# A change to a kernel

A Trainium2 kernel in raw Bass. Each change is traced through the code before it is run; then its result is given, and at the end why.

## The inputs

The reference program's inputs, by name, type and shape:

~~~text
L0_attn_x: float32 [32, 256, 128]
L0_attn_W_qkv: float32 [384, 128]
L0_attn_W_out: float32 [128, 128]
L0_ffn_wqkv: float32 [2, 128, 1536]
L0_ffn_q_scale: float32 [2, 64]
L0_ffn_k_scale: float32 [2, 64]
L0_ffn_wo: float32 [2, 512, 128]
L0_ffn_ln_g: float32 [2, 128]
L0_ffn_ln_b: float32 [2, 128]
L0_ffn_w1: float32 [2, 128, 682]
L0_ffn_b1: float32 [2, 682]
L0_ffn_w2: float32 [2, 341, 128]
L0_ffn_b2: float32 [2, 128]
~~~

## The kernel

This version passes the check below. Parts that the changes do not touch are left out, as marked.

~~~python
import numpy as np
from contextlib import ExitStack
import concourse.bass as bass
from concourse import mybir
F32 = mybir.dt.float32
F32R = mybir.dt.float32r
BF16 = mybir.dt.bfloat16
ALU = mybir.AluOpType
ACT = mybir.ActivationFunctionType
AX = mybir.AxisListType
SEQS, T, D = 32, 256, 128
TILES = T // 128
EPS = 1e-5
MASKED = -1e30
HA, DA = 16, 8
CHUNKS = HA // 4
SCALE_A = float(np.float32(1.0) / np.sqrt(np.float32(DA)))
HB, DB, WINDOW = 8, 64, 64
# ... lines 19 to 21 left out
HC = 114
DEPTH = 2
def live(seq):
    return not isinstance(seq, int) or 0 <= seq < SEQS
def count(seq, per_seq, unit=0):
    return seq * per_seq + unit + 1
# ... lines 28 to 32 left out
def build(nc, t, out):
    with ExitStack() as ctx:
        def sb(name, shape, dt=F32):
            return ctx.enter_context(nc.sbuf_tensor(name, shape, dt))
        quad = ctx.enter_context(nc.psum_tensor("quad", [128, 4, 512], F32))
        banks = [quad[:, i, :] for i in range(4)]
        banks += [ctx.enter_context(nc.psum_tensor(f"bank{i}", [128, 512], F32)) for i in range(4, 8)]
# ... lines 40 to 47 left out
        m["half_stats"] = sb("half_stats", [128, 2, SEQS * TILES, 6])
        window = window_buffers(nc, ctx)
        mlp = mlp_buffers(nc, ctx, window)
        constants(nc, ctx, t, window, mlp)
        with nc.Fori(0, DEPTH) as layer:
            window_stage(nc, t, m, quad, banks, window, layer)
# ... lines 54 to 72 stand in the diff
def attention_stage(nc, t, m, banks):
    xa, z, ident, identb, eps = (m[k] for k in ("xa", "z", "ident", "identb", "eps"))
    with ExitStack() as ctx:
        def sb(name, shape, dt=F32):
            return ctx.enter_context(nc.sbuf_tensor("a_" + name, shape, dt))
        def sem(name):
            return ctx.enter_context(nc.semaphore("a_" + name))
        w_qk = sb("w_qk", [128, 4, 128])
        w_v = sb("w_v", [128, 128])
# ... lines 82 to 84 left out
        mask_q = sb("mask_q", [128, 3 * 128])
# ... lines 86 to 89 left out
        ones = sb("ones", [128, 32])
# ... lines 91 to 100 left out
        rot_c = sb("rot_c", [128, 2, T])
        rot_s = sb("rot_s", [128, 2, T])
# ... lines 103 to 112 left out
        probs = sb("probs", [128, 8, 384])
        log_den = sb("log_den", [128, T])
        inv_den = sb("inv_den", [128, T])
        oT = sb("oT", [128, CHUNKS, T])
        bank_s, bank_p, bank_o, bank_m, bank_6, bank_7 = banks[0:2], banks[2:4], banks[4], banks[5], banks[6], banks[7]
# ... lines 118 to 132 left out
        z_set = sem("z_set")
        xT_mm = sem("xT_mm")
        xT_set = sem("xT_set")
        qk_mm = sem("qk_mm")
        swap_mm = sem("swap_mm")
        v_mm = sem("v_mm")
# ... lines 139 to 146 left out
        s_mm = sem("s_mm")
        max_set = sem("max_set")
        m_step = sem("m_step")
        mT_mm = sem("mT_mm")
        mT_set = sem("mT_set")
        p_mm = sem("p_mm")
# ... lines 153 to 156 left out
        o_mm = sem("o_mm")
# ... lines 158 to 160 left out
        out_mm = sem("out_mm")
        xa_set = sem("xa_set")
        dve_held, pe_held, pool_held = sem("dve_held"), sem("pe_held"), sem("pool_held")
# ... lines 164 to 173 left out
        def periods(eng, period):
            for p in range(-2, 4):
                period(p, p % 2)
            with eng.Fori(2, (SEQS - 2) // 2) as i:
                for par in range(2):
                    period(i * 2 + par, par)
            for p in range(SEQS - 2, SEQS + 2):
                period(p, p % 2)
# ... lines 182 to 230 left out
            def period(p, par):
                for k in range(16):
                    s, h = e_head(p, k)
                    if live(s):
                        mask(s, h)
                    if k == 15 and live(p - 2):
                        pool.wait_ge(rstd2_set, count(p - 2, 1))
                        norm_apply(p - 2, z[:, rows(p - 2), :], mean_var2, rstd2, z_centred, z_set)
                    if k == 11 and live(p + 2):
                        pool.wait_ge(rstd_set, count(p + 2, 1))
                        if live(p + 1):
                            pool.wait_ge(xT_mm, count(p + 1, 1))
                        norm_apply(p + 2, xn[:], mean_var, rstd, xn_centred, xn_set)
                    if k == 8:
                        add_rotated(p)
                    if k == 10:
                        low_part(p)
# ... lines 248 to 326 left out
            def weigh(s, c, par):
                pe.wait_ge(p_set, count(s, 16, 4 * c + 3))
                if c == 0:
                    pe.wait_ge(v_set, count(s, 1))
                if c > 0 or live(s - 1):
                    pe.wait_ge(oT_set, count(s, 4, c - 1))
                for half in range(2):
                    for kt in range(2):
                        for j in range(4):
                            h = 4 * c + j
                            lhs = v[par][:, kt, h, :] if half == 0 else ones[:]
                            dst = bank_o[32 * j:32 * j + 32, half * T + kt * 128:half * T + 256]
                            src = probs[:, h % 8, 0:256] if kt == 0 else probs[:, h % 8, 256:384]
                            last = nc.tensor.matmul(dst, lhs, src, start=(kt == 0), stop=(kt == 1), skip_group_check=True)
                last.then_inc(o_mm, 1)
# ... lines 342 to 479 left out
        def _(act):
# ... lines 481 to 496 left out
            def invert_den(s, c):
                act.wait_ge(o_mm, count(s, 4, c))
                if c > 0 or live(s - 1):
                    act.wait_ge(invd_set, count(s, 4, c - 1))
                nc.scalar.activation(log_den[:], bank_o[:, T:2 * T], ACT.Ln).then_inc(logd_set, 1)
                act.wait_ge(logd_set, count(s, 4, c))
                if c > 0 or live(s - 1):
                    act.wait_ge(oT_set, count(s, 4, c - 1))
                nc.scalar.activation(inv_den[:], log_den[:], ACT.Exp, scale=-1.0).then_inc(invd_set, 1)
# ... lines 506 to 512 left out
            def period(p, par):
# ... lines 514 to 547 left out
def window_stage(nc, t, m, quad, banks, w, layer):
    z, ident, identb = m["z"], m["ident"], m["identb"]
    bank_o, bank_m, bank_6, bank_7 = banks[4:8]
    partsT = bank_m[:, 0:T // 2].bitcast(BF16)
    g = w
    s_ = w["sems"]
    def count(seq, per_seq, unit=0):
        return (layer * SEQS + seq) * per_seq + unit + 1
    def periods(eng, period):
        for p in range(-2, 4):
            period(p, p % 2)
        with eng.Fori(2, (SEQS - 2) // 2) as i:
            for par in range(2):
                period(i * 2 + par, par)
        for p in range(SEQS - 2, SEQS + 2):
            period(p, p % 2)
    def rows(seq):
        return bass.ds(seq * TILES, TILES) if not isinstance(seq, int) else slice(seq * TILES, seq * TILES + TILES)
    UNITS = ("q heads 0-3", "k heads 0-3", "q heads 4-7", "k heads 4-7")
    with nc.Block() as block:
        @block.sync
# ... lines 569 to 574 stand in the diff
                pool.wait_ge(s_["rot"], count(s, 8, 2 * u + 1))
                if live(s - 1):
                    pool.wait_ge(s_["normed"], count(s - 1, 4, u))
                for half in range(2):
                    nc.gpsimd.tensor_tensor(g["unit"][u][:, half, :], g["rot_c"][u % 2][:, half, :],
                                            g["rot_s"][u % 2][:, 1 - half, :], ALU.add).then_inc(s_["summed"], 1)
            def period(p, par):
                if live(p + 2):
                    if live(p + 1):
                        pool.wait_ge(s_["hT_mm"], count(p + 1, 1))
                    pool.sem_inc(s_["pool_held"], 1)
                    nc.gpsimd.tensor_copy(g["z_in"][:], z[:, rows(p + 2), :]).then_inc(s_["z_in"], 1)
                if live(p + 1):
                    for u in (1, 2, 3):
                        add_halves(p + 1, u)
                if live(p + 2):
                    pool.wait_ge(s_["hT_hi"], count(p + 2, 1))
                    if live(p):
# ... lines 593 to 604 stand in the diff
        @block.tensor
        def _(pe):
            pe.wait_ge(s_["w_in"], 64 * (layer + 1))
            pe.wait_ge(s_["w_lo"], 2 * (layer + 1))
            def transpose_z(s):
                pe.wait_ge(s_["z_in"], count(s, 1))
# ... lines 611 to 617 left out
                    last = nc.tensor.transpose(bank_m[:, i * 128:(i + 1) * 128], g["z_in"][:, i, :], ident[:])
                last.then_inc(s_["hT_mm"], 1)
            def project_qk(s, u, par):
                if u == 0:
                    pe.wait_ge(s_["hT_lo"], count(s, 1))
                if u > 0 or live(s - 1):
                    pe.wait_ge(s_["rot"], count(s, 8, 2 * u - 1))
                for half in range(2):
                    dst, c = bank_6[:, half * T:(half + 1) * T], slice((2 * u + half) * 128, (2 * u + half + 1) * 128)
                    nc.tensor.matmul(dst, g["w_qk_hi"][:, c], g["hT_hi"][par][:], start=True, stop=False)
                    nc.tensor.matmul(dst, g["w_qk_hi"][:, c], g["hT_lo"][par][:], start=False, stop=False)
# ... lines 629 to 638 stand in the diff
                nc.tensor.matmul(bank_7[:], lo, g["w_v_hi"][:], start=False, stop=True).then_inc(s_["v_mm"], 1)
            def sum_squares(s):
                pe.wait_ge(s_["squares"], count(s, 4, 3))
                if live(s + 1):
                    pe.wait_ge(s_["hT_psum"], count(s + 1, 2, 1))
                else:
                    pe.wait_ge(s_["mT"], count(s - 2, 1))
                for half in range(2):
                    for u in range(4):
# ... lines 648 to 664 stand in the diff
            def score(s, group, par):
                pe.wait_ge(s_["normed"], count(s, 4, 2 * group + 1))
                if live(s - 2 + group):
                    pe.wait_ge(s_["p"], count(s - 2 + group, 2, 1 - group))
                elif group == 1 or live(s - 1):
                    pe.wait_ge(s_["max"], count(s - 1 + group, 4, 3 - 2 * group))
                for half in range(2):
                    q, k = strips(s, group, par, 0, half), strips(s, group, par, 1, half)
                    for j in range(4):
                        nc.tensor.matmul(quad[:, j, 0:128], q[j][:, 0:128], k[j][:, 0:128], start=(half == 0), stop=False,
                                         skip_group_check=True)
                    for j in range(4):
                        nc.tensor.matmul(quad[:, j, 128:320], q[j][:, 128:256], k[j][:, 64:256], start=False, stop=False,
                                         skip_group_check=True)
                for j in range(4):
                    last = nc.tensor.matmul(quad[:, j, 0:320], identb[:], g["mask_q"][:], start=False, stop=True,
                                            skip_group_check=True)
                last.then_inc(s_["s_mm"], 1)
            def score_t(s, group, par):
# ... lines 684 to 689 left out
                for half in range(2):
                    q, k = strips(s, group, par, 0, half), strips(s, group, par, 1, half)
                    for j in range(4):
                        nc.tensor.matmul(quad[:, j, 0:192], k[j][:, 0:128], q[j][:, 0:192], start=(half == 0), stop=False,
                                         skip_group_check=True)
                    for j in range(4):
                        nc.tensor.matmul(quad[:, j, 192:320], k[j][:, 128:256], q[j][:, 128:256], start=False, stop=False,
                                         skip_group_check=True)
                r = [slice(32 * j, 32 * j + 6) for j in range(4)]
                nm = g["neg_maxT"][par]
                for j in range(4):
                    nc.tensor.matmul(quad[:, j, 0:192], g["head_row"][r[j], group, :], nm[r[j], 0:192], start=False, stop=False,
                                     skip_group_check=True)
                for j in range(4):
                    nc.tensor.matmul(quad[:, j, 192:320], g["head_row"][r[j], group, :], nm[r[j], 128:256], start=False, stop=False,
                                     skip_group_check=True)
                for j in range(4):
# ... lines 707 to 728 stand in the diff
                    pe.wait_ge(s_["z_set"], count(s - 2, 1))
                elif live(s + 1):
                    pe.wait_ge(s_["ssq"], count(s + 1, 1))
                pe.sem_inc(s_["pe_held"], 1)
                for i in range(2):
# ... lines 734 to 740 stand in the diff
                    pe.wait_ge(s_["ssq"], count(s + 3, 1))
                elif live(s + 1):
                    pe.wait_ge(s_["mT"], count(s + 1, 1))
                elif live(s - 1):
                    pe.wait_ge(s_["z_set"], count(s - 1, 1))
                for c in range(4):
                    last = nc.tensor.matmul(bank_m[:, i * 128:(i + 1) * 128], g["oT"][par][:, c, i * 128:(i + 1) * 128],
                                            g["w_o"][:, c * D:(c + 1) * D], start=(c == 0), stop=(c == 3))
                last.then_inc(s_["out_mm"], 1)
            def period(p, par):
                if live(p):
# ... lines 752 to 767 stand in the diff
                    project_qk(p + 1, 3, 1 - par)
                if live(p):
                    project_v(p, 1, par)
                if live(p + 2):
# ... lines 772 to 775 left out
                    sum_squares(p + 1)
                if live(p - 1):
                    weigh(p - 1, 0, 1 - par)
                if live(p + 2):
# ... lines 780 to 788 stand in the diff
                if live(p + 2):
                    project_qk(p + 2, 1, par)
            periods(pe, period)
        @block.vector
        def _(dve):
            dve.wait_ge(s_["w_in"], 64 * (layer + 1))
            for side in range(2):
# ... lines 796 to 818 left out
                nc.vector.tensor_scalar(parts[:, :, :, 0:2], mx, -1.0, None, ALU.mult).then_inc(s_["cut"], 1)
# ... lines 820 to 825 left out
                nc.vector.tensor_copy(parts[:, :, :, 2:4], rest[0][:]).then_inc(s_["cut"], 1)
                dve.wait_ge(s_["cut"], count(s, 5, 2))
                nc.vector.tensor_tensor(rest[1][:], rest[0][:], parts[:, :, :, 2:4], ALU.subtract).then_inc(s_["cut"], 1)
                dve.wait_ge(s_["cut"], count(s, 5, 3))
                nc.vector.tensor_copy(parts[:, :, :, 4:6], rest[1][:]).then_inc(s_["cut"], 1)
# ... lines 831 to 835 left out
            def rotate(s, u):
                dve.wait_ge(s_["squares"], count(s, 4, u))
                if u >= 2 or live(s - 1):
                    dve.wait_ge(s_["summed"], 2 * count(s, 4, u - 2))
                src = bank_6[:].rearrange("p (a t) -> p a t", a=2)
                nc.vector.tensor_tensor(g["rot_c"][u % 2][:], src, g["tab_c"][:, u % 2], ALU.mult).then_inc(s_["rot"], 1)
                nc.vector.tensor_tensor(g["rot_s"][u % 2][:], src, g["tab_s"][:, u % 2], ALU.mult).then_inc(s_["rot"], 1)
            def clip_squares(s):
                dve.wait_ge(s_["ssq_mm"], count(s, 1))
                if live(s - 1):
# ... lines 846 to 865 stand in the diff
                                        bank_m[:, 0:T].rearrange("p (t d) -> p t d", d=D), ALU.add).then_inc(s_["z_set"], 1)
            def half_stats(s):
                dve.wait_ge(s_["z_set"], count(s, 1))
                dve.sem_inc(s_["dve_held"], 1)
                for i in range(TILES):
                    for half in range(2):
                        nc.vector.bn_stats(m["half_stats"][:, half, s * TILES + i, :],
                                           z[:, s * TILES + i, half * 64:half * 64 + 64]).then_inc(s_["half_stats"], 1)
            def period(p, par):
                if live(p + 1):
                    rotate(p + 1, 1)
                if live(p):
                    row_max(p, 0, par)
# ... lines 879 to 891 stand in the diff
                    rotate(p + 1, 3)
                if live(p):
                    row_max(p, 1, par)
                if live(p + 1):
                    clip_squares(p + 1)
                if live(p):
                    cut_max(p, par)
                if live(p - 1):
# ... lines 900 to 907 stand in the diff
                    add_out(p - 2)
            periods(dve, period)
            half_stats(SEQS - 1)
        @block.scalar
        def _(act):
            nc.scalar.preload_act_table_set("natural_log_exp_and_others")
            act.wait_ge(s_["w_in"], 64 * (layer + 1))
            for name in ("w_qk", "w_v"):
                nc.scalar.activation(g[name + "_hi"][:], g[name], ACT.Copy).then_inc(s_["w_hi"], 1)
# ... lines 917 to 932 stand in the diff
                if live(s - 1):
                    act.wait_ge(s_["ssq_mm"], count(s - 1, 1))
                elif u == 0:
                    act.wait_ge(s_["w_lo"], 2 * (layer + 1))
                nc.scalar.activation(g["sq"][u], bank_6[:].rearrange("p (a t) -> p a t", a=2), ACT.Square).then_inc(s_["squares"], 1)
            def invert_norms(s):
                act.wait_ge(s_["ssq"], count(s, 1))
                if live(s - 1):
                    act.wait_ge(s_["rnorm"], count(s - 1, 1))
# ... lines 942 to 953 stand in the diff
                    act.wait_ge(s_["hT_lo"], count(s - 1, 1))
                nc.scalar.activation(g["hT"][0:64, :], bank_m[0:64, 0:T], ACT.Copy).then_inc(s_["hT_psum"], 1)
                nc.scalar.activation(g["hT"][64:128, 1:T], bank_m[64:128, 0:T - 1], ACT.Copy).then_inc(s_["hT_psum"], 1)
            def high_hT(s, par):
                act.wait_ge(s_["hT_psum"], count(s, 2, 1))
                if live(s - 2):
                    act.wait_ge(s_["v_mm"], count(s - 2, 2, 1))
                nc.scalar.activation(g["hT_hi"][par][:], g["hT"][:], ACT.Copy).then_inc(s_["hT_hi"], 1)
# ... lines 962 to 980 stand in the diff
                    square(p + 1, 3)
                if live(p):
                    set_v(p, 1, par)
                if live(p + 2):
                    set_hT(p + 2)
                    high_hT(p + 2, par)
                if live(p - 1):
                    invert_den(p - 1, 0)
                if live(p + 1):
                    invert_norms(p + 1)
                if live(p + 2):
# ... lines 992 to 998 stand in the diff
        return ctx.enter_context(nc.sbuf_tensor("b_" + name, shape, dt))
# ... lines 1000 to 1029 stand in the diff
    z, xa, ident = m["z"], m["xa"], m["ident"]
    g = w
    s_ = w["sems"]
    N = SEQS * TILES
    stats, mv, rb, rb_next = m["half_stats"], g["mv"], g["rb"], g["rb_next"]
    def count(seq, per_seq, unit=0):
        return (layer * SEQS + seq) * per_seq + unit + 1
# ... lines 1037 to 1040 left out
    with nc.Block() as block:
# ... lines 1042 to 1060 left out
        def _(dve):
# ... lines 1062 to 1069 left out
            means, squares = (stats[:, :, :, i:6:3].rearrange("p h n e -> p n h e") for i in (1, 2))
# ... lines 1071 to 1100 left out
    def periods(eng, period):
        for p in range(-2, 4):
            period(p, p % 2)
        with eng.Fori(2, (SEQS - 2) // 2) as i:
            for par in range(2):
                period(i * 2 + par, par)
        for p in range(SEQS - 2, SEQS + 2):
            period(p, p % 2)
    bank_g, bank_a, bank_2 = banks[0:2], banks[2:4], banks[4:6]
    bank_t, bank_o = banks[6], banks[7]
    with nc.Block() as block:
        @block.gpsimd
        def _(pool):
            def period(p, par):
                if live(p + 1):
                    pool.wait_ge(s_["hT_hi"], count(p + 1, 1))
                    nc.gpsimd.tensor_tensor(g["hT_lo"][1 - par][:], g["hT"][1 - par][:], g["hT_hi"][1 - par][:].bitcast(F32),
                                            ALU.subtract).then_inc(s_["hT_lo"], 1)
                    pool.wait_ge(s_["xn"], count(p + 1, 4, 3))
                    nc.gpsimd.tensor_tensor(z[:, rows(p + 1), :], z[:, rows(p + 1), :],
                                            g["b_2"][:].unsqueeze(1).broadcast_to([128, TILES, D]), ALU.add).then_inc(s_["zb"], 1)
                if live(p - 2):
                    pool.wait_ge(s_["z_set"], count(p - 2, 1))
                    if live(p - 4):
                        pool.wait_ge(s_["stored"][par], landed(layer * SEQS + p - 4, par))
                    nc.gpsimd.tensor_tensor(g["res"][par][:], z[:, rows(p - 2), :], xa[:, rows(p - 2), :],
                                            ALU.add).then_inc(s_["res"], 1)
# ... lines 1128 to 1130 left out
            def period(p, par):
                if live(p - 2):
                    sp.wait_ge(s_["res"], count(p - 2, 1))
                    if live(p - 4):
                        sp.wait_ge(s_["stored"][par], landed(layer * SEQS + p - 4, par))
                    sp.sem_inc(s_["sp_held"], 1)
                    dst = out[bass.ds(p - 2, 1)] if not isinstance(p, int) else out[p - 2:p - 1]
                    sp.dma_start(dst.rearrange("n (t p) d -> p (n t) d", p=128), g["res"][par][:]
                                 ).then_inc(s_["stored"][par], 16)
# ... lines 1140 to 1176 left out
        def _(act):
# ... lines 1178 to 1197 left out
            def period(p, par):
                if live(p + 1):
                    set_hT(p + 1, 1 - par)
                if live(p):
                    gelu(p, par)
            periods(act, period)
        @block.vector
        def _(dve):
            def period(p, par):
# ... lines 1207 to 1211 left out
                if live(p - 1):
                    q = 1 - par
                    for c in range(3):
# ... lines 1215 to 1218 left out
                        src = bank_2[q][0:HC, T:2 * T] if c == 2 else bank_a[q][0:HC, c * T:(c + 1) * T]
# ... lines 1220 to 1232 left out
def mlp_buffers(nc, ctx, window):
    def sb(name, shape, dt=F32):
        return ctx.enter_context(nc.sbuf_tensor("c_" + name, shape, dt))
# ... lines 1236 to 1241 left out
    for name, shape in (("hT", [128, T]), ("gate", [HC, 3, T]), ("hid", [HC, 3, T]), ("res", [128, TILES, D])):
# ... lines 1243 to 1250 left out
def layouts(x):
# ... lines 1252 to 1274 left out
    pair = (np.arange(128) % DA) // 2
# ... lines 1276 to 1282 left out
    for side, order in enumerate(((0, 0, 1), (0, 1, 0))):
        for h in range(HA):
            for slot, part in enumerate(order):
                for d in range(DA):
                    sel[DA * h + d, side, part, h // 4, 32 * (h % 4) + DA * slot + d] = 1
    c["a_sel"] = sel.reshape(128, -1)
    wqkv = x["L0_ffn_wqkv"]
    inner = HB * DB
# ... lines 1291 to 1298 stand in the diff
    inv_freq = (1.0 / np.float32(10000.0) ** (half_idx / DB)).astype(f)
    pos = np.arange(T, dtype=f)
    ang = (pos[:, None] * inv_freq[None, :]).astype(f)
    base = ((half_idx + np.float32(0.4 * DB)) / np.float32(1.4 * DB)).astype(f)
# ... lines 1303 to 1305 left out
    tab = [[NORM_SHIFT * QK_SCALE * cos * xpos, NORM_SHIFT * QK_SCALE * sin * xpos],
           [NORM_SHIFT * cos / xpos, NORM_SHIFT * sin / xpos]]
    c["b_rope"] = np.stack([np.stack([np.tile(a.T, (4, 1)) for a in side], 1) for side in tab], 1).astype(f)
    head = np.arange(128) // 32
# ... lines 1310 to 1319 stand in the diff
    q, k = np.where(n < 192, n, n - 64), np.where(n < 192, p, 128 + p)
    c["b_mask_k"] = np.where((q >= k) & (q <= k + WINDOW), 0.0, MASKED).astype(bf)
    hr = np.zeros((128, 2, 128), f)
    for j in range(4):
        for part in range(3):
            for group in range(2):
                hr[32 * j + 2 * part + group, group, :] = 1
# ... lines 1327 to 1352 left out
~~~

## The check

Each version is built for the chip and then run in the instruction-level simulator with its race detector on. The run must end, and the outputs must be finite and agree with the reference within bounds. A version can fail by a data race, a semaphore race, a deadlock, NaN or inf, wrong values, a read of memory that it has not written, or a refusal by the build. The simulator fills memory that was never written with NaN and refuses most reads of bytes that still belong to an earlier tile. The race detector takes semaphore waits and drains, with what follows from them, as order. Queue order serves between TensorE's matmuls and transposes, except in the row-tile case below; on another engine it does not order a compute instruction's write after an earlier compute instruction's read, whatever the distance. It also counts as data races, when nothing orders them, two engines on one PSUM bank and 32-partition quadrant, reads included; two matmuls from different row tiles of one tiling mode into one bank and quadrant; and two Pool instructions in which different Q7 cores both read or both write the same 16 partitions, the cores being counted from each operand's start partition. A wait on an engine's compute instruction covers its earlier compute instructions. Most reads of SBUF or PSUM bytes last written under another tensor's name are refused, padding included.

## Change 1, to the kernel above

~~~diff
--- before.py
+++ after.py
@@ -54,19 +54,17 @@
             mlp_stage(nc, t, m, banks, mlp, layer, out)
 def constants(nc, ctx, t, window, mlp):
     loaded = ctx.enter_context(nc.semaphore("const_loaded"))
-    names = ("rope", "head_sum", "head_rep", "mask_q", "mask_k", "head_row")
+    names = ("rope", "head_sum", "mask_q", "mask_k", "head_row")
     with nc.Block() as block:
         @block.sync
         def _(sp):
             for name in names:
-                dst = window[name] if name == "head_rep" else window[name][:]
-                sp.dma_start(dst, t["b_" + name]).then_inc(loaded, 16)
+                sp.dma_start(window[name][:], t["b_" + name]).then_inc(loaded, 16)
             sp.wait_ge(loaded, 16 * len(names))
         @block.vector
         def _(dve):
             nc.vector.memset(window["hT"][64:128, 0:1], 0.0)
             dve.wait_ge(loaded, 16 * len(names))
-            nc.vector.tensor_copy(window["head_rep_r"][:], window["head_rep"])
             nc.vector.memset(mlp["zeros"][:], 0.0)
             nc.vector.memset(window["ones"][:], 1.0)
             nc.vector.memset(window["parts"][:], 0.0)
@@ -569,6 +567,16 @@
         def _(sp):
             for name in ("w_qk", "w_v", "w_o", "scales"):
                 sp.dma_start(g[name] if name in ("w_qk", "w_v") else g[name][:], t["b_" + name][bass.ds(layer, 1)].rearrange("l p n -> p (l n)")).then_inc(s_["w_in"], 16)
+            def period(p, par):
+                s = p + 1
+                if live(s):
+                    sp.wait_ge(s_["rnorm"], count(s, 1))
+                    if live(s - 1):
+                        sp.wait_ge(s_["normed"], count(s - 1, 4, 3))
+                    for u in range(4):
+                        norms = g["rn"][32 * u:32 * u + 4, :]
+                        sp.dma_start(g["rep"][u][:], norms.unsqueeze(1).broadcast_to([4, 32, T])).then_inc(s_["rep_in"], 16)
+            periods(sp, period)
         @block.gpsimd
         def _(pool):
             def add_halves(s, u):
@@ -593,12 +601,6 @@
                         pool.wait_ge(s_["v_mm"], count(p, 2, 1))
                     nc.gpsimd.tensor_tensor(g["hT_lo"][par][:], g["hT"][:], g["hT_hi"][par][:].bitcast(F32),
                                             ALU.subtract).then_inc(s_["hT_lo"], 1)
-                if live(p + 1):
-                    pool.wait_ge(s_["rn_hi"], count(p + 1, 1))
-                    if live(p):
-                        pool.wait_ge(s_["rep_mm"], count(p, 2, 1))
-                    nc.gpsimd.tensor_tensor(g["rn_lo"][:], g["rn"][:], g["rn_hi"][:].bitcast(F32),
-                                            ALU.subtract).then_inc(s_["rn_lo"], 1)
                 if live(p + 2):
                     add_halves(p + 2, 0)
             periods(pool, period)
@@ -629,10 +631,10 @@
                     last = nc.tensor.matmul(dst, g["w_qk_lo"][:, c], g["hT_hi"][par][:], start=False, stop=True)
                 last.then_inc(s_["qk_mm"], 1)
             def project_v(s, i, par):
-                if i == 0:
-                    pe.wait_ge(s_["normed"], count(s, 4, 3))
-                if i == 1:
-                    pe.wait_ge(s_["v"], count(s, 2, 0))
+                if i == 0 and live(s - 2):
+                    pe.wait_ge(s_["logd"], count(s - 2, 2, 1))
+                elif i == 1 or live(s - 1):
+                    pe.wait_ge(s_["v"], count(s, 2, i - 1))
                 hi, lo = (g[part][par][:, i * 128:(i + 1) * 128] for part in ("hT_hi", "hT_lo"))
                 nc.tensor.matmul(bank_7[:], hi, g["w_v_hi"][:], start=True, stop=False)
                 nc.tensor.matmul(bank_7[:], hi, g["w_v_lo"][:], start=False, stop=False)
@@ -648,17 +650,6 @@
                         last = nc.tensor.matmul(bank_m[32 * u:32 * u + 32, 0:T], g["head_sum"][:], g["sq"][u][:, half, :],
                                                 start=(half == 0), stop=(half == 1), skip_group_check=True)
                 last.then_inc(s_["ssq_mm"], 1)
-            def repeat_norms(s, pair):
-                pe.wait_ge(s_["rn_lo"], count(s, 1))
-                if pair == 1:
-                    pe.wait_ge(s_["normed"], count(s, 4, 1))
-                elif live(s - 1):
-                    pe.wait_ge(s_["v"], count(s - 1, 2, 1))
-                for i in range(2):
-                    dst, rep = bank_7[:, i * T:(i + 1) * T], g["head_rep_r"][:, (2 * pair + i) * 128:(2 * pair + i + 1) * 128]
-                    nc.tensor.matmul(dst, rep, g["rn_hi"][:], start=True, stop=False)
-                    last = nc.tensor.matmul(dst, rep, g["rn_lo"][:], start=False, stop=True)
-                last.then_inc(s_["rep_mm"], 1)
             def strips(s, group, par, side, half):
                 unit = g["heads"][par][2 * group + side]
                 return [unit[32 * j:32 * j + 32, half, :] for j in range(4)]
@@ -707,22 +698,26 @@
                     last = nc.tensor.matmul(quad[:, j, 0:320], identb[:], g["mask_k"][:], start=False, stop=True,
                                             skip_group_check=True)
                 last.then_inc(s_["p_mm"], 1)
-            def weigh(s, c, par):
-                pe.wait_ge(s_["p"], count(s, 2, c // 2))
-                if c == 0:
-                    pe.wait_ge(s_["v"], count(s, 2, 1))
-                if c > 0 or live(s - 1):
-                    pe.wait_ge(s_["oT"], count(s, 4, c - 1))
-                for den in range(2):
+            def weigh(s, group, par):
+                pe.wait_ge(s_["p"], count(s, 2, group))
+                pe.wait_ge(s_["v"], count(s + 1 if live(s + 1) else s, 2, 1))
+                if group > 0 or live(s - 1):
+                    pe.wait_ge(s_["oT"], count(s, 2, group - 1))
+                def head_tiles(dst, lhs, first):
                     for kt in range(2):
-                        for a in range(2):
-                            h = 2 * c + a
-                            src = g["probs"][:, h, 192:320] if kt else g["probs"][:, h, 0:192]
-                            lhs = g["ones"][:] if den else g["v"][par][:, kt, h * DB:(h + 1) * DB]
-                            dst = bank_o[64 * a:64 * a + 64, den * T + (128 if kt else 0):den * T + (256 if kt else 192)]
-                            last = nc.tensor.matmul(dst, lhs, src, start=(kt == 0 and den == 0), stop=(kt == 1),
-                                                    skip_group_check=True)
-                last.then_inc(s_["o_mm"], 1)
+                        for j in range(4):
+                            src = g["probs"][:, 4 * group + j, 192:320] if kt else g["probs"][:, 4 * group + j, 0:192]
+                            last = nc.tensor.matmul(dst[32 * j:32 * j + 32, (128 if kt else 0):(256 if kt else 192)], lhs(kt, j), src,
+                                                    start=(kt == 0 and first), stop=(kt == 1), skip_group_check=True)
+                    return last
+                def v_of(half):
+                    def lhs(kt, j):
+                        at = ((2 * group + half) * 4 + j) * 32
+                        return g["v"][par][:, kt, at:at + 32]
+                    return lhs
+                head_tiles(bank_7[:, 0:T], lambda kt, j: g["ones"][:], True).then_inc(s_["den_mm"], 1)
+                head_tiles(bank_o[:, 0:T], v_of(0), True)
+                head_tiles(bank_o[:, T:2 * T], v_of(1), False).then_inc(s_["o_mm"], 1)
             def transpose_max(s):
                 pe.wait_ge(s_["cut"], count(s, 5, 4))
                 if live(s - 2):
@@ -734,7 +729,7 @@
                     last = nc.tensor.transpose(partsT[:, i * 128:(i + 1) * 128], g["parts"][:, i, :], identb[:])
                 last.then_inc(s_["mT_mm"], 1)
             def project_out(s, i, par):
-                pe.wait_ge(s_["oT"], count(s, 4, 3))
+                pe.wait_ge(s_["oT"], count(s, 2, 1))
                 if i == 1:
                     pass
                 elif live(s + 3):
@@ -752,16 +747,12 @@
                     score(p, 0, par)
                 if live(p - 1):
                     transpose_max(p - 1)
-                if live(p):
-                    repeat_norms(p, 1)
                 if live(p - 2):
-                    weigh(p - 2, 2, par)
+                    weigh(p - 2, 1, par)
                 if live(p + 1):
                     project_qk(p + 1, 2, 1 - par)
                 if live(p - 1):
                     score_t(p - 1, 0, 1 - par)
-                if live(p - 2):
-                    weigh(p - 2, 3, par)
                 if live(p):
                     project_v(p, 0, par)
                 if live(p + 1):
@@ -780,9 +771,6 @@
                     project_qk(p + 2, 0, par)
                 if live(p - 1):
                     score_t(p - 1, 1, 1 - par)
-                    weigh(p - 1, 1, 1 - par)
-                if live(p + 1):
-                    repeat_norms(p + 1, 0)
                 if live(p - 2):
                     project_out(p - 2, 0, par)
                     project_out(p - 2, 1, par)
@@ -846,20 +834,22 @@
                     dve.wait_ge(s_["log_norm"], count(s - 1, 1))
                 nc.vector.tensor_scalar(g["ssq"][:], bank_m[:, 0:T], NORM_MIN ** 2, None, ALU.max).then_inc(s_["ssq"], 1)
             def apply_norms(s, pair, par):
-                dve.wait_ge(s_["rep_mm"], count(s, 2, pair))
+                dve.wait_ge(s_["rep_in"], 64 * count(s, 1))
                 dve.wait_ge(s_["summed"], 2 * count(s, 4, 2 * pair + 1))
                 if live(s - 2):
                     dve.wait_ge(s_["p_mm"], count(s - 2, 2, pair))
                 for side in range(2):
                     u = 2 * pair + side
                     nc.vector.tensor_tensor(g["heads"][par][u][:], g["unit"][u][:],
-                                            bank_7[:, side * T:(side + 1) * T].unsqueeze(1).broadcast_to([128, 2, T]),
+                                            g["rep"][u][:].unsqueeze(1).broadcast_to([128, 2, T]),
                                             ALU.mult).then_inc(s_["normed"], 1)
-            def set_oT(s, c, par):
-                dve.wait_ge(s_["invd"], count(s, 4, c))
-                if c == 0 and live(s - 2):
+            def set_oT(s, group, par):
+                dve.wait_ge(s_["invd"], count(s, 2, group))
+                dve.wait_ge(s_["o_mm"], count(s, 2, group))
+                if group == 0 and live(s - 2):
                     dve.wait_ge(s_["out_mm"], count(s - 2, 2, 1))
-                nc.vector.tensor_tensor(g["oT"][par][:, c, :], bank_o[:, 0:T], g["inv_den"][:], ALU.mult).then_inc(s_["oT"], 1)
+                nc.vector.tensor_tensor(g["oT"][par][:, 2 * group:2 * group + 2, :], bank_o[:].rearrange("p (h t) -> p h t", h=2),
+                                        g["inv_den"][:].unsqueeze(1).broadcast_to([128, 2, T]), ALU.mult).then_inc(s_["oT"], 1)
             def add_out(s):
                 dve.wait_ge(s_["out_mm"], count(s, 2, 1))
                 nc.vector.tensor_tensor(z[:, rows(s), :], z[:, rows(s), :],
@@ -879,13 +869,11 @@
                 if live(p - 1):
                     set_max(p - 1, 1 - par)
                 if live(p - 2):
-                    set_oT(p - 2, 2, par)
+                    set_oT(p - 2, 1, par)
                 if live(p):
                     apply_norms(p, 1, par)
                 if live(p + 1):
                     rotate(p + 1, 2)
-                if live(p - 2):
-                    set_oT(p - 2, 3, par)
                 if live(p - 3):
                     half_stats(p - 3)
                 if live(p + 1):
@@ -900,8 +888,6 @@
                     set_oT(p - 1, 0, 1 - par)
                 if live(p + 2):
                     rotate(p + 2, 0)
-                if live(p - 1):
-                    set_oT(p - 1, 1, 1 - par)
                 if live(p + 1):
                     apply_norms(p + 1, 0, 1 - par)
                 if live(p - 2):
@@ -917,16 +903,16 @@
             def exp_group(s, group):
                 act.wait_ge(s_["p_mm"], count(s, 2, group))
                 if live(s - 1):
-                    act.wait_ge(s_["o_mm"], count(s - 1, 4, 2 * group + 1))
+                    act.wait_ge(s_["o_mm"], count(s - 1, 2, group))
                 nc.scalar.activation(g["probs"][:, 4 * group:4 * group + 4, :], quad[:, :, 0:320], ACT.Exp).then_inc(s_["p"], 1)
-            def invert_den(s, c):
-                act.wait_ge(s_["o_mm"], count(s, 4, c))
-                if c > 0 or live(s - 1):
-                    act.wait_ge(s_["invd"], count(s, 4, c - 1))
-                nc.scalar.activation(g["log_den"][:], bank_o[:, T:2 * T], ACT.Ln).then_inc(s_["logd"], 1)
-                act.wait_ge(s_["logd"], count(s, 4, c))
-                if c > 0 or live(s - 1):
-                    act.wait_ge(s_["oT"], count(s, 4, c - 1))
+            def invert_den(s, group):
+                act.wait_ge(s_["den_mm"], count(s, 2, group))
+                if group > 0 or live(s - 1):
+                    act.wait_ge(s_["invd"], count(s, 2, group - 1))
+                nc.scalar.activation(g["log_den"][:], bank_7[:, 0:T], ACT.Ln).then_inc(s_["logd"], 1)
+                act.wait_ge(s_["logd"], count(s, 2, group))
+                if group > 0 or live(s - 1):
+                    act.wait_ge(s_["oT"], count(s, 2, group - 1))
                 nc.scalar.activation(g["inv_den"][:], g["log_den"][:], ACT.Exp, scale=-1.0).then_inc(s_["invd"], 1)
             def square(s, u):
                 act.wait_ge(s_["qk_mm"], count(s, 4, u))
@@ -942,12 +928,8 @@
                 nc.scalar.activation(g["log_ssq"][:], g["ssq"][:], ACT.Ln, scale=NORM_SHIFT ** 2).then_inc(s_["log_norm"], 1)
                 act.wait_ge(s_["log_norm"], count(s, 1))
                 if live(s - 1):
-                    act.wait_ge(s_["rn_lo"], count(s - 1, 1))
+                    act.wait_ge(s_["rep_in"], 64 * count(s - 1, 1))
                 nc.scalar.activation(g["rn"][:], g["log_ssq"][:], ACT.Exp, scale=-0.5).then_inc(s_["rnorm"], 1)
-                act.wait_ge(s_["rnorm"], count(s, 1))
-                if live(s - 1):
-                    act.wait_ge(s_["rep_mm"], count(s - 1, 2, 1))
-                nc.scalar.activation(g["rn_hi"][:], g["rn"][:], ACT.Copy).then_inc(s_["rn_hi"], 1)
             def set_hT(s):
                 act.wait_ge(s_["hT_mm"], count(s, 1))
                 if live(s - 1):
@@ -962,19 +944,17 @@
             def set_v(s, i, par):
                 act.wait_ge(s_["v_mm"], count(s, 2, i))
                 if live(s - 2):
-                    act.wait_ge(s_["o_mm"], count(s - 2, 4, 3))
+                    act.wait_ge(s_["o_mm"], count(s - 2, 2, 1))
                 nc.scalar.activation(g["v"][par][:, i, :], bank_7[:], ACT.Copy).then_inc(s_["v"], 1)
             def period(p, par):
                 if live(p + 1):
                     square(p + 1, 1)
                 if live(p - 2):
-                    invert_den(p - 2, 2)
+                    invert_den(p - 2, 1)
                 if live(p + 1):
                     square(p + 1, 2)
                 if live(p - 1):
                     exp_group(p - 1, 0)
-                if live(p - 2):
-                    invert_den(p - 2, 3)
                 if live(p):
                     set_v(p, 0, par)
                 if live(p + 1):
@@ -992,7 +972,6 @@
                     square(p + 2, 0)
                 if live(p - 1):
                     exp_group(p - 1, 1)
-                    invert_den(p - 1, 1)
             periods(act, period)
 def window_buffers(nc, ctx):
     def sb(name, shape, dt=F32):
@@ -1000,30 +979,29 @@
     g = {name: sb(name, shape) for name, shape in dict(
         sq_all=[128, 4 * 2 * T], w_o=[128, 4 * D], scales=[128, 4],
         rope=[128, 2, 2, T], tab_c=[128, 2, 2, T], tab_s=[128, 2, 2, T],
-        head_sum=[128, 32], ones=[128, DB],
+        head_sum=[128, 32], ones=[128, 32],
         z_in=[128, TILES, D], ssq=[128, T], log_ssq=[128, T], rn=[128, T],
         probs=[128, HB, 320], log_den=[128, T], inv_den=[128, T], hT=[128, T],
     ).items()}
-    for name, shape, n in (("oT", [128, 4, T], 2), ("rot_c", [128, 2, T], 2), ("rot_s", [128, 2, T], 2), ("unit", [128, 2, T], 4),
+    for name, shape, n in (("oT", [128, 4, T], 2), ("rot_c", [128, 2, T], 2), ("rot_s", [128, 2, T], 2), ("unit", [128, 2, T], 4), ("rep", [128, T], 4),
                            ("v", [128, TILES, HB * DB], 2), ("row_max", [128, 2, HB], 2), ("rest", [128, 2, 4, 2], 2)):
         g[name] = [sb(f"{name}{i}", shape) for i in range(n)]
     g["heads"] = [[sb(f"heads{i}_{u}", [128, 2, T]) for u in range(4)] for i in range(2)]
     sq = g["sq_all"]
     g["sq"] = [sq[:, u * 2 * T:(u + 1) * 2 * T].rearrange("p (a t) -> p a t", a=2) for u in range(4)]
-    g["w_qk"], g["w_v"], g["head_rep"] = sq[:, 0:8 * 128], sq[:, 8 * 128:8 * 128 + HB * DB], sq[:, 0:4 * 128]
-    for name, width in (("w_qk", 8 * 128), ("w_v", HB * DB), ("rn", T)):
+    g["w_qk"], g["w_v"] = sq[:, 0:8 * 128], sq[:, 8 * 128:8 * 128 + HB * DB]
+    for name, width in (("w_qk", 8 * 128), ("w_v", HB * DB)):
         for part in ("_hi", "_lo"):
             g[name + part] = sb(name + part, [128, width], F32R)
     for part in ("hT_hi", "hT_lo"):
         g[part] = [sb(f"{part}{i}", [128, T], F32R) for i in range(2)]
-    g["head_rep_r"] = sb("head_rep_r", [128, 4 * 128], F32R)
     g["mask_q"] = sb("mask_q", [128, 320], BF16)
     g["mask_k"] = sb("mask_k", [128, 320], BF16)
     g["head_row"] = sb("head_row", [128, 2, 128], BF16)
     g["parts"] = sb("parts", [128, 2, 128], BF16)
     g["neg_maxT"] = [sb(f"neg_maxT{i}", [128, T], BF16) for i in range(2)]
-    names = """w_in normed p_mm rot summed hT_mm z_in z_set ssq hT_psum hT_hi hT_lo rn_hi rn_lo w_hi w_lo v v_mm qk_mm squares ssq_mm mT rnorm rep_mm
-        max s_mm p oT o_mm cut mT_mm out_mm tables log_norm logd invd half_stats pe_held dve_held pool_held""".split()
+    names = """w_in normed p_mm rot summed hT_mm z_in z_set ssq hT_psum hT_hi hT_lo rep_in w_hi w_lo v v_mm qk_mm squares ssq_mm mT rnorm
+        max s_mm p oT den_mm o_mm cut mT_mm out_mm tables log_norm logd invd half_stats pe_held dve_held pool_held""".split()
     g["sems"] = {name: ctx.enter_context(nc.semaphore("b_" + name)) for name in names}
     return g
 def mlp_stage(nc, t, m, banks, w, layer, out):
@@ -1291,8 +1269,9 @@
     cols = [side * inner + (4 * g + j) * DB + half * 32 + d
             for g in range(2) for side in range(2) for half in range(2) for j in range(4) for d in range(32)]
     c["b_w_qk"] = wqkv[:, :, cols]
-    c["b_w_v"] = wqkv[:, :, 2 * inner:]
-    c["b_w_o"] = x["L0_ffn_wo"].reshape(DEPTH, 4, 128, D).transpose(0, 2, 1, 3).reshape(DEPTH, 128, 4 * D)
+    o_rows = np.array([(4 * g + j) * DB + half * 32 + d for g in range(2) for half in range(2) for j in range(4) for d in range(32)])
+    c["b_w_v"] = wqkv[:, :, 2 * inner + o_rows]
+    c["b_w_o"] = x["L0_ffn_wo"][:, o_rows].reshape(DEPTH, 4, 128, D).transpose(0, 2, 1, 3).reshape(DEPTH, 128, 4 * D)
     c["b_scales"] = np.stack([np.tile(x[name][:, half * 32:half * 32 + 32], (1, 4))
                               for name in ("L0_ffn_q_scale", "L0_ffn_k_scale") for half in range(2)], 2)
     half_idx = np.arange(0, DB, 2, dtype=f)
@@ -1310,10 +1289,6 @@
     hs = np.zeros((128, 32), f)
     hs[np.arange(128), head] = 1
     c["b_head_sum"] = hs
-    rep = np.zeros((128, 4, 128), f)
-    for u in range(4):
-        rep[32 * u + head, u, np.arange(128)] = 1
-    c["b_head_rep"] = rep.reshape(128, -1)
     p, n = np.arange(128)[:, None], np.arange(320)[None, :]
     q, k = np.where(n < 128, p, 128 + p), np.where(n < 128, n, n - 64)
     c["b_mask_q"] = np.where((q >= k) & (q <= k + WINDOW), 0.0, MASKED).astype(bf)
~~~

### Trace

1. Hunks in order.
- `constants`: the `head_rep` load and its rounding copy go.
- SP gains a loop of four DMAs per sequence from `rn` to `rep[u]`, counted on `rep_in`. Pool loses `rn_lo`.
- PE: `project_v` gets new waits and `repeat_norms` goes. `weigh` works per group of four heads, with denominators in `bank_7[:, 0:T]` (`den_mm`) and values in `bank_o` (`o_mm`). The schedule thins out.
- DVE: `apply_norms` reads `rep`, and `set_oT` writes two chunks. Its calls halve.
- ACT: `invert_den` reads `bank_7`, counts become 2 per sequence, and `rn_hi` goes.
- Buffers: `rep` 4 × [128, T] comes, `rn_hi`, `rn_lo` and `head_rep_r` go, and `ones` is [128, 32].
- Host: `o_rows` permutes `w_v` and `w_o`.

2. Does the DMA fetch the right norms? `head_sum` puts head j in column j, so `bank_m[32u + j]` holds unit u, head j. `rn` has the same rows. The source `g["rn"][32 * u:32 * u + 4, :]` broadcast to [4, 32, T] has a partition step in dim 0, a step of 0, then T elements. Row-major, element (j, i) lands on destination partition 32j + i. `unit[u]` holds head j at 32j..32j+31, so the values match. The Trainium skill says a DMA source may repeat and that only dim 0 may step partitions; both hold. Both sides hold 128·256 = 32768 F32 elements and there is no cast, so the SP queue can issue it. The dims differ, [128, T] against [4, 32, T]; the Trainium skill's page on DMA describes the split over engines from each side's slowest dim, here 128 and 4, so k = 4. Whether the builder wants equal shapes is not shown by a printed line.

3. Can `rep_in` be met by mixed DMAs? Four DMAs of 16 make 64 per sequence. For s = 0 the wait is 64, for s = 5 in layer 0 it is 384, for s = 31 in layer 1 it is 4096. The DMAs of s follow `sp.wait_ge(s_["normed"], count(s - 1, 4, 3))`, and that `normed` follows DVE's wait for the full 64·s. ACT's wait for s - 1 stands before its `rnorm` for s, which SP awaits. Each threshold is therefore the sum of all issued increments.

4. `rep` and `rn` hazards. `rep[u]` is overwritten after `normed(s-1, 3)`, which covers the four reads. `rn` is rewritten after `rep_in` of s - 1, so the DMA reads are over. The RAW order comes from `rnorm`, then `rep_in`. At s = 0 of layer 1 the earlier waits have drained in the previous block.

5. Order on `bank_7`. PE issues per period p: `weigh(p-2,1)`, `project_v(p,0)`, `project_v(p,1)`, `weigh(p-1,0)`.
- p = 0: v(0,0) is free and v(0,1) awaits v count 1.
- p = 1: v(1,0) awaits `count(1,2,-1)` = 2, so v(0,1) has been read. `weigh(0,0)` awaits v(1,1) = 4.
- p = 2: `weigh(0,1)` awaits `oT` 1. That `set_oT` waited for `invd` 1, which follows `logd` 1, so the first denominators are read. v(2,0) awaits `logd` 2.
- p = 10: v(10,0) awaits `logd` `count(8,2,1)` = 18, and `weigh(9,0)` awaits v 22.
- p = 32: no v is issued. `weigh(31,0)` awaits v 64 and `oT` `count(31,2,-1)` = 62, hence `logd` 62. p = 33: `weigh(31,1)` awaits `oT` 63.
No write overtakes an ACT read, and DVE no longer touches this bank.

6. Does `bank_o` hold? `weigh` awaits the previous `oT`, the last DVE read. `set_oT` awaits `o_mm`, while ACT reads only `bank_7`. PE writing `bank_o` beside ACT on `bank_7` uses different banks.

7. Written-bits, traced. Half 0, kt 0 starts on columns 0:192 in each of four quadrants, clearing that quadrant's bank bits. kt 1 on 128:256 adds on 128:192 and overwrites 192:256. Half 1 has `first` False: columns 256:448 have clear bits and are overwritten, then 384:512 adds on 384:448 and overwrites the rest. Half 1 writes only columns 256:512, so half 0 data stay. The denominators do the same with their own start in `bank_7`. All matmuls have K = 128, so there are no separate row tiles. `ones` [128, 32] is memset whole.

8. Layout: `v` column ((2g+half)·4+j)·32+d is head 4g+j, dim 32·half+d, as in `o_rows`. `oT` chunk 2g+half, partition 32j+d, meets `w_o` chunk c in the same order. `inv_den` at 32j..32j+31 is that head's denominator and serves both halves. `set_oT` has one PSUM and one SBUF input and writes [128, 2, T]; it is legal.

9. Reuse of `probs`, `v`, `log_den`, `inv_den`. `exp_group(s,g)` awaits `o_mm(s-1,g)`, and `set_v` awaits `o_mm(s-2,1)`; `o_mm` comes after the denominators on PE, so it covers them. `log_den` is rewritten after `invd`, and `inv_den` after the previous `oT`. `oT[par]` awaits `out_mm(s-2,1)`, whose group 1 is behind group 0.

10. What did the removed waits carry? `project_v`'s `normed` guarded DVE reads of `bank_7`, now gone. Its `hT_lo` data were awaited in `project_qk(s,0)`. `score` has its own `normed` wait. `heads` are guarded by `p_mm(s-2,pair)`, kept. Pool's `rn_hi` wait guarded only `rn_lo`; `add_halves` still awaits `rot` and `normed`.

11. Deadlock, a middle period. PE `weigh(p-2,1)` needs p(p-2,1) from the last period. ACT `invert_den(p-2,1)` follows, releasing `project_v(p,0)` and `set_oT(p-2,1)`. `weigh(p-1,0)` needs p(p-1,0) and v(p,1), both ahead of ACT's `invert_den(p-1,0)`. DVE `clip_squares(p+1)` precedes `set_oT(p-1,0)`, and ACT runs `invert_den(p-1,0)` before `invert_norms(p+1)`. SP then needs `rnorm(p+1)` and `normed(p,3)`, the latter early in DVE's period. `rotate(p+2,0)` needs `square(p+2,0)`, behind `invert_norms`, whose `rep_in(p)` is already complete. `apply_norms(p+1,0)` then runs. `project_out` awaits `oT(p-2,1)` and `ssq(p+1)`, both earlier. No cycle. At p = -1, SP awaits `rnorm` 1 alone; p = 31 onward issues nothing new for s = 32.

12. Space: `rep` adds 4 KiB per partition, while `rn_hi`, `rn_lo` and `head_rep_r` free 4 KiB, and `ones` shrinks by 128 B. The alias `head_rep` in `sq_all` has no printed reader left. The unseen lines of `score_t`, `set_max` and `mlp_buffers` could hold an old name or count, but no printed line shows one.

13. Weighing: no fault follows from the printed lines. The riskiest new access is the denominator matmul into `bank_7`, shared with the value projections; `weigh`'s v wait for s + 1 and `project_v`'s `logd` wait close it. The remaining doubt is whether the broadcast DMA's differing shapes build. The forecast is a pass.

Verdict before the run: it passes the check (chance of passing: 79 in 100).

### Result

The version passed the check. It also gave the right result on a Trainium2 chip.

## Why change 1 passed

A near version failed with a data race:

~~~text
PsumBankConflict: PSUM bank conflict (core 0): DVE READ(bank5) and the earlier PE WRITE(bank5) both use PSUM bank 5, partitions 0-31, and nothing orders them: the earlier instruction is PE instruction #5559 and engine DVE is only synchronized with PE instructions through #5554.
Prior Instruction I-6001 :  PE Matmult out=[dt.float32@bank5_set+384:[[512, 32], [1, 128]]] in=[dt.float32@b_probs_set+192:[[2560, 128], [1, 128]], dt.float32@b_ones_set:[[32, 128], [1, 32]]] start_tensor_calc=False stop_tensor_calc=True tile_size=(128, 32) tile_position=(0, 0) 
[cut]
~~~

From that version to this one (the hunks that bear on the fault; 10 others are left out):

~~~diff
--- before.py
+++ after.py
@@ -570,4 +568,14 @@
             for name in ("w_qk", "w_v", "w_o", "scales"):
                 sp.dma_start(g[name] if name in ("w_qk", "w_v") else g[name][:], t["b_" + name][bass.ds(layer, 1)].rearrange("l p n -> p (l n)")).then_inc(s_["w_in"], 16)
+            def period(p, par):
+                s = p + 1
+                if live(s):
+                    sp.wait_ge(s_["rnorm"], count(s, 1))
+                    if live(s - 1):
+                        sp.wait_ge(s_["normed"], count(s - 1, 4, 3))
+                    for u in range(4):
+                        norms = g["rn"][32 * u:32 * u + 4, :]
+                        sp.dma_start(g["rep"][u][:], norms.unsqueeze(1).broadcast_to([4, 32, T])).then_inc(s_["rep_in"], 16)
+            periods(sp, period)
         @block.gpsimd
         def _(pool):
@@ -630,8 +632,8 @@
                 last.then_inc(s_["qk_mm"], 1)
             def project_v(s, i, par):
-                if i == 0:
-                    pe.wait_ge(s_["normed"], count(s, 4, 3))
-                if i == 1:
-                    pe.wait_ge(s_["v"], count(s, 2, 0))
+                if i == 0 and live(s - 2):
+                    pe.wait_ge(s_["logd"], count(s - 2, 2, 1))
+                elif i == 1 or live(s - 1):
+                    pe.wait_ge(s_["v"], count(s, 2, i - 1))
                 hi, lo = (g[part][par][:, i * 128:(i + 1) * 128] for part in ("hT_hi", "hT_lo"))
                 nc.tensor.matmul(bank_7[:], hi, g["w_v_hi"][:], start=True, stop=False)
@@ -649,15 +651,4 @@
                                                 start=(half == 0), stop=(half == 1), skip_group_check=True)
                 last.then_inc(s_["ssq_mm"], 1)
-            def repeat_norms(s, pair):
-                pe.wait_ge(s_["rn_lo"], count(s, 1))
-                if pair == 1:
-                    pe.wait_ge(s_["normed"], count(s, 4, 1))
-                elif live(s - 1):
-                    pe.wait_ge(s_["v"], count(s - 1, 2, 1))
-                for i in range(2):
-                    dst, rep = bank_7[:, i * T:(i + 1) * T], g["head_rep_r"][:, (2 * pair + i) * 128:(2 * pair + i + 1) * 128]
-                    nc.tensor.matmul(dst, rep, g["rn_hi"][:], start=True, stop=False)
-                    last = nc.tensor.matmul(dst, rep, g["rn_lo"][:], start=False, stop=True)
-                last.then_inc(s_["rep_mm"], 1)
             def strips(s, group, par, side, half):
                 unit = g["heads"][par][2 * group + side]
@@ -710,6 +701,5 @@
             def weigh(s, group, par):
                 pe.wait_ge(s_["p"], count(s, 2, group))
-                if group == 0:
-                    pe.wait_ge(s_["v"], count(s, 2, 1))
+                pe.wait_ge(s_["v"], count(s + 1 if live(s + 1) else s, 2, 1))
                 if group > 0 or live(s - 1):
                     pe.wait_ge(s_["oT"], count(s, 2, group - 1))
@@ -726,5 +716,5 @@
                         return g["v"][par][:, kt, at:at + 32]
                     return lhs
-                head_tiles(bank_m[:, T:2 * T], lambda kt, j: g["ones"][:], True).then_inc(s_["den_mm"], 1)
+                head_tiles(bank_7[:, 0:T], lambda kt, j: g["ones"][:], True).then_inc(s_["den_mm"], 1)
                 head_tiles(bank_o[:, 0:T], v_of(0), True)
                 head_tiles(bank_o[:, T:2 * T], v_of(1), False).then_inc(s_["o_mm"], 1)
@@ -849,5 +835,5 @@
                 nc.vector.tensor_scalar(g["ssq"][:], bank_m[:, 0:T], NORM_MIN ** 2, None, ALU.max).then_inc(s_["ssq"], 1)
             def apply_norms(s, pair, par):
-                dve.wait_ge(s_["rep_mm"], count(s, 2, pair))
+                dve.wait_ge(s_["rep_in"], 64 * count(s, 1))
                 dve.wait_ge(s_["summed"], 2 * count(s, 4, 2 * pair + 1))
                 if live(s - 2):
@@ -856,5 +842,5 @@
                     u = 2 * pair + side
                     nc.vector.tensor_tensor(g["heads"][par][u][:], g["unit"][u][:],
-                                            bank_7[:, side * T:(side + 1) * T].unsqueeze(1).broadcast_to([128, 2, T]),
+                                            g["rep"][u][:].unsqueeze(1).broadcast_to([128, 2, T]),
                                             ALU.mult).then_inc(s_["normed"], 1)
             def set_oT(s, group, par):
@@ -924,5 +910,5 @@
                 if group > 0 or live(s - 1):
                     act.wait_ge(s_["invd"], count(s, 2, group - 1))
-                nc.scalar.activation(g["log_den"][:], bank_m[:, T:2 * T], ACT.Ln).then_inc(s_["logd"], 1)
+                nc.scalar.activation(g["log_den"][:], bank_7[:, 0:T], ACT.Ln).then_inc(s_["logd"], 1)
                 act.wait_ge(s_["logd"], count(s, 2, group))
                 if group > 0 or live(s - 1):
~~~

The easiest place to break is the bank that holds the denominators. `head_tiles(bank_7[:, 0:T], lambda kt, j: g["ones"][:], True)` puts them where only PE writes and only ACT reads, because `apply_norms` now takes its factor from `g["rep"][u]`. PE and ACT are ordered there by `weigh`'s waits on `v` and `oT` and by `project_v`'s wait on `logd` or `v`.

The near version wrote the denominators to `bank_m[:, T:2 * T]`. Its message names a PE write at `bank5_set+384` with `b_ones_set` as the stationary operand, and a DVE read of bank 5 on partitions 0-31. The DVE side is likely `clip_squares(p + 1)`, which reads `bank_m[:, 0:T]` after `ssq_mm`. PE issues `weigh(p - 1, 0)` directly after `sum_squares(p + 1)`. The fifth denominator matmul is kt 1, j 0, at column 256 + 128 = 384; that fits #5559 against #5554.

Disjoint columns do not help. The check states the rule by bank and 32-partition quadrant, and the Trainium skill's page on PSUM says such a pair raises `PSUM_COLLISION` on trn2 when the two accesses overlap in time. The near version on a chip: not run.

The trace in hindsight. The forecast was right. Step 5 decided it, with step 6: its thresholds recount as 2, 4, 18, 22, 64, 62 and 63, and `bank_7` is left to PE and ACT alone. The pass settles the doubt of steps 2 and 13, whether the [128, T] against [4, 32, T] broadcast DMA builds and delivers the right rows. It also settles step 12's open point on unseen lines of `score_t`, `set_max` and `mlp_buffers`, which was marked as unprinted. The chip result supports the DMA reading in step 2. Steps 5 and 10 noted that DVE had left `bank_7`, but the trace did not say that a bank whose DVE reads no wait orders against the denominator matmuls would have failed; the near version shows it.

To carry over. When a matmul output moves to another PSUM bank, list every engine that touches any column of that bank in the same quadrants, and find the wait that orders each pair, disjoint columns included.
